# A change to a kernel

A Trainium2 kernel in raw Bass. Each change is traced through the code before it is run; then its result is given, and at the end why.

## The inputs

From the reference program:

~~~python
kernel_name = 'mk_metaformer_d4_conv_nhwc128_r4_5825f9'
~~~

The reference program's inputs, by name, type and shape:

~~~text
x: float32 [32, 16, 16, 32]
L0_conv_w_qkv: float32 [32, 384]
L0_conv_w_out: float32 [128, 32]
L0_conv_b_out: float32 [32]
L0_conv_ln_scale: float32 [32]
L0_ffn_sigma: float32 [16]
L0_ffn_phi: float32 [1024, 16]
L0_ffn_M_u: float32 [4, 3, 32, 32]
L0_ffn_M_phi_plus: float32 [4, 16, 32, 32]
L0_ffn_M_phi_minus: float32 [4, 16, 32, 32]
L0_ffn_log_weights: float32 [4]
L0_ffn_gumbel: float32 [4]
L1_conv_Wa1: float32 [32, 16]
L1_conv_ba1: float32 [16]
L1_conv_Wa2: float32 [32, 16]
L1_conv_ba2: float32 [16]
L1_conv_Wb1: float32 [32, 16]
L1_conv_bb1: float32 [16]
L1_conv_Wb2: float32 [32, 16]
L1_conv_bb2: float32 [16]
L1_conv_ln2_g: float32 [16]
L1_conv_ln2_b: float32 [16]
L1_conv_Wg: float32 [32, 32]
L1_conv_bg: float32 [32]
L1_conv_Wz: float32 [16, 32]
L1_conv_bz: float32 [32]
L1_ffn_W: float32 [32, 32]
L1_ffn_V: float32 [32, 32]
L1_ffn_gamma: float32 [32]
L1_ffn_beta: float32 [32]
L2_conv_W: float32 [9, 32, 32]
L2_ffn_gate_w: float32 [16, 32]
L2_ffn_gate_b: float32 [16]
L2_ffn_weight1: float32 [16, 33, 128]
L2_ffn_weight2: float32 [16, 129, 32]
L3_conv_W: float32 [9, 32, 32]
L3_ffn_W: float32 [32, 32]
L3_ffn_V: float32 [32, 32]
L3_ffn_gamma: float32 [32]
L3_ffn_beta: float32 [32]
~~~

## The kernel

This version passes the check below. Parts that the changes do not touch are left out, as marked.

~~~python
import math
from contextlib import ExitStack
import numpy as np
import concourse.bass as bass
from concourse import mybir
F32 = mybir.dt.float32
I32 = mybir.dt.int32
ALU = mybir.AluOpType
ACT = mybir.ActivationFunctionType
AX = mybir.AxisListType.X
P = 128
B, H, W, C = 32, 16, 16, 32
T = H * W
NQ = P // C
G = B // NQ
NT = T // NQ
CH = 4
BANK = G * T // CH
QH = NT // CH
TC = T // CH
QT = TC // 4
HEADS, DH = 4, 32
KF = 16
FRACS = 4
AR = 3
CT = 16
E, HID, TOPK = 16, 128, 8
# ... lines 28 to 35 stand in the diff
BUSY_DRAIN = 1
ACT_BD, ACT_BD_FIRST = 3, 2
RES = 8
PASS = T // RES
HALF = G // 2
STEPS = 17
LAST_RES = (STEPS - 1) % RES
# ... lines 43 to 49 left out
FILTER_ROWS = [(at + to, rows) for at in (0, 64)
               for to, rows in ((0, slice(0, KF)), (KF, slice(64, 64 + AR)), (KF + AR, slice(KF + AR, 64)))]
SPEC_ROWS = [(at + to, rows) for at in (0, 64)
             for to, rows in ((0, slice(0, KF)), (KF, slice(64, 64 + AR)), (32, slice(32, 32 + KF)))]
# ... lines 54 to 60 left out
CONSTS = [("centre", P), ("mean32", P), ("ident", P), ("quarter", P), ("ones", 1), ("par16", 8)]
# ... lines 62 to 82 left out
def build(nc, force_steps=True, **d):
    x, out = d["x"], d["out"]
    with ExitStack() as ctx:
# ... lines 86 to 92 left out
        xn = sb("xn", [P, G * T])
        xnQ = xn[:, :].rearrange("p (g t) -> p g t", g=G)
        xnH = xR[:, :, :].rearrange("p t b -> p (t b)").rearrange("p (h g w) -> p h g w", h=H, g=G)
        sq = sb("sq", [P, 2, BANK])
# ... lines 97 to 106 left out
        bank = ctx.enter_context(nc.psum_tensor("bank", [P, 8, BANK], F32))
# ... lines 108 to 115 left out
        centre = c_["centre"]
        mean32 = c_["mean32"]
        ident, ones, quarter = c_["ident"], c_["ones"], c_["quarter"]
# ... lines 119 to 173 left out
        unsettled = sb("unsettled", [1, 2], I32)
        block = ctx.enter_context(nc.Block())
        s = {}
        def S(name):
            if name not in s:
                s[name] = sem(name)
            return s[name]
# ... lines 181 to 194 left out
        def ln_at(k):
            return CH * k - (3 if k > 2 else 0)
        def norm_of(i):
            return i // CH if i < ln_at(2) + 1 else (i + 3) // CH
        def var_bank(i):
            if i == ln_at(7):
                return CH - 1
            return [2, 4, 6, 4, 6, 6, 6, 6, 6][norm_of(i)] + i % 2
# ... lines 203 to 206 left out
        def ln_centre(pe, i, src):
            pe.matmul(bank[:, centre_bank(i), :], centre, src, start=True, stop=True).then_inc(S("ln_centred"), 1)
        def ln_spread(pe, i):
            pe.wait_ge(S("ln_squared"), i + 1)
            if i >= 2:
                pe.wait_ge(S("ln_logged"), i - 1)
            pe.matmul(bank[:, var_bank(i), :], mean32, sq[:, i % 2, :], start=True, stop=True)\
                .then_inc(S("ln_var"), 1)
        def ln_pe(pe, k, src, ready, centre_of=ln_centre):
            ready(0)
            centre_of(pe, ln_at(k), src(0))
            for j in range(CH):
                if j + 1 < CH:
# ... lines 220 to 232 stand in the diff
                    at_ = 2 * (g % 2) + h
                    last = pe.matmul(bank[:, j, at_ * P:at_ * P + P], xQ[:, g, HT * h:HT * h + HT], centre,
                                     start=True, stop=True)
            last.then_inc(S("tok_centred"), 1)
        def centre_rows(pe):
            for q in range(NQ):
                for r in range(NQ):
# ... lines 240 to 251 stand in the diff
                act.wait_ge(S("ln_var"), i - 1)
            act.activation(sq[:, i % 2, :], bank[:, centre_bank(i), :], ACT.Square).then_inc(S("ln_squared"), 1)
        def ln_rstd(act, i):
            act.wait_ge(S("ln_var"), i + 1)
            if i >= 2:
                act.wait_ge(S("ln_rstd"), i - 1)
            act.activation(lnv[:, i % 2, :], bank[:, var_bank(i), :], ACT.Ln, bias=LN_EPS[norm_of(i)])\
                .then_inc(S("ln_logged"), 1)
            act.wait_ge(S("ln_logged"), i + 1)
            if i >= 2:
                act.wait_ge(S("ln_applied"), i - 1)
            act.activation(rs[:, i % 2, :], lnv[:, i % 2, :], ACT.Exp, scale=-0.5).then_inc(S("ln_rstd"), 1)
        def ln_act(act, k):
            ln_square(act, ln_at(k))
            for j in range(CH):
                if j + 1 < CH:
                    ln_square(act, ln_at(k) + j + 1)
                ln_rstd(act, ln_at(k) + j)
        def ln_dve(dve, k, apply=None):
            for j in range(CH):
                i = ln_at(k) + j
                dve.wait_ge(S("ln_rstd"), i + 1)
                if apply is None:
                    dve.tensor_tensor(flat(xn, j), bank[:, j, :], rs[:, i % 2, :], ALU.mult)\
                        .then_inc(S("ln_applied"), 1)
# ... lines 277 to 279 left out
        def cut(n):
            at[0] += n
            assert at[0] <= (9216 if at[1] is attn_scratch else 24000)
# ... lines 283 to 323 left out
        moved = cut(2)
# ... lines 325 to 329 left out
        carry = cut(H * 6 * B).rearrange("p (h w b) -> p h w b", h=H, w=6)
# ... lines 331 to 354 left out
        xs, x4 = (a.rearrange("p (r m g) -> p r m g", r=NQ, g=G) for a in (xRf, xQf))
        def four_rows(a, j):
            return a[:, :, QT * j:QT * j + QT, :]
# ... lines 358 to 366 left out
        def store_first(engine, qs):
            engine.wait_ge(S("x_early"), 2 * RES - LAST_RES - 1)
            for q in qs:
                store(engine, q, FIRST_OUT, "stored")
        def store_last(engine, qs):
            engine.wait_ge(S("x_early"), 2 * RES)
            for q in qs:
                store(engine, q, LAST_OUT, "stored")
        def pooled_to(q, par):
            return pool_[64 * par:64 * par + C, 0:E // 2, q:B:NQ].rearrange("p e g -> p g e")
        def pooled_of(q, par):
            return bank[C * q:C * q + C, 0, :].rearrange("p (g m) -> p g m", g=G)[:, :, E * q + par:E * q + E:2]
        def load_x(engine, half, qs):
            gs = slice(G // 2 * half, G // 2 * half + G // 2)
            for q in qs:
                engine.dma_start(xN[C * q:C * q + C, gs, :, :],
                                 x.rearrange("(g q) (h v) w c -> q (h v w) g c", q=NQ, v=1)
                                 [q].rearrange("(r k) g c -> r g k c", k=8)[:, gs]).then_inc(S(f"x_in{half}"), 16)
        @block.sync
        def _(sp):
            def load(name, dst, src):
                sp.dma_start(dst, src).then_inc(S(name), 16)
            load("fw_in", w_stu[:, T + 1:], d["w_stu"][:, T + 1:])
            load_x(sp, 0, (0, 1))
            load("centre_in", consts[:, 0:2 * P], d["consts"][:, 0:2 * P])
            load_x(sp, 1, (0, 1))
            load("w_attn_in", w_attn[:, :], d["w_attn"])
            load("consts_in", consts[:, 2 * P:], d["consts"][:, 2 * P:])
            for to, rows in FILTER_ROWS:
                load("w_stu_in", w_stu[to:to + rows.stop - rows.start, 0:T + 1], d["w_stu"][rows, 0:T + 1])
            sp.wait_ge(S("zeroed"), RAW_ZERO)
            for to, rows in SPEC_ROWS:
                load("w_spec_in", wm_raw[to:to + rows.stop - rows.start, :, :].rearrange("p f m -> p (f m)"), d["w_spec"][rows, :])
            load("w_fft_in", arena[:, AT_FFT:AT_FFT + N_FFT], w_fft)
            load("w_late_in", w_late[:, :], d["w_late"])
            sp.wait_ge(S("zeroed"), FILT_ZERO)
            sp.wait_ge(S("filt_sb"), C // 2)
            sp.wait_ge(S("spectra"), C)
            for n in (3, 2):
                for r in range(NQ):
                    sp.dma_start(toep[C * r:C * r + C, SEG_AT[n]:SEG_AT[n] + SEG_T[n], :],
                                 filt[C * n:C * n + C, AR - r:AR - r + SEG_T[n], :]).then_inc(S(f"toep{n}_in"), 16)
            sp.wait_ge(S("back_f"), 3)
            for par in range(2):
                load("w_moe", w1[64 * par:64 * par + C + 1, :, :],
# ... lines 412 to 418 stand in the diff
        def _(pool):
            n = [0]
            def link(ins):
                n[0] += 1
# ... lines 423 to 425 left out
            pool.sem_inc(S("zeroed"), 1)
            link(pool.memset(filt[:, 0:AR, :], 0.0))
            pool.sem_inc(S("zeroed"), 1)
            link(pool.memset(wm_raw[:, :, :], 0.0))
            pool.sem_inc(S("zeroed"), 1)
            def q_normalise(u):
                pool.wait_ge(S("q_weight"), u + 1)
                link(pool.tensor_tensor(qn[:, u % QN, :], qe[:, u % 2, :], qn[:, u % QN, :], ALU.mult))
                pool.sem_inc(S("q_norm"), 1)
            def spread_turn(m):
                pool.wait_ge(S("filt_sb"), m + 1)
                for w_ in (1, 0):
                    to = slice(0, 2 * C if w_ else P)
                    pool.tensor_copy(w_f[w_][to, m::C // 2, :, :],
                                     turned[to, w_, m % TURNS, :, :].rearrange("p k (n i) -> p k n i", i=FI))\
                        .then_inc(S("spectra"), 1)
            for u in range(U):
# ... lines 443 to 445 left out
                if u == 0:
                    pool.wait_ge(S("sig4"), 1)
                    link(pool.tensor_scalar(phi_cols[:, 0:T:2], phi_cols[:, 0:T:2], sig4[:, :], None, ALU.mult))
                    link(pool.tensor_scalar(phi_cols[:, 1:T:2], phi_cols[:, 1:T:2], odd_sig4[:, :], None, ALU.mult))
                    pool.sem_inc(S("phi_cols"), 1)
# ... lines 451 to 454 left out
                if n_ == FRACS - 1:
                    pool.sem_inc(S("wm_seg"), 1)
            pool.wait_ge(S("stu_ps"), 1)
            for par in range(2):
                link(pool.memset(b_s[:, par::2, W * (1 - par):W * (1 - par) + W], 0.0))
            pool.sem_inc(S("b_zero"), 1)
            def add_states(i):
                pool.wait_ge(S("x_early"), RES * (i + 1))
# ... lines 463 to 469 stand in the diff
            pool.wait_ge(S("x_tri"), CH)
            def guess(i):
                for h in range(2):
                    link(pool.memset(y_[:, h, RES - 1, 1:PASS + 1, :], 0.5))
                    link(pool.memset(y_[:, h, RES - 1, 0:1, :], 0.0))
                pool.sem_inc(S("y_guess"), 1)
            guess(0)
            add_states(0)
            def experts():
                pool.wait_ge(S("ln_applied"), ln_at(7))
# ... lines 480 to 482 left out
                def diagonal(j):
                    pool.wait_ge(S("moe_sum"), j + 1)
                    link(pool.tensor_scalar(share_d[:, j, :], ident, mo[:, 8 + j:9 + j], None, ALU.mult))
                    pool.sem_inc(S("share_d"), 1)
# ... lines 487 to 489 left out
            pool.wait_ge(S("x_back"), 2 * CH)
            guess(1)
        @block.tensor
        def _(pe):
            mm = pe.matmul
            def full(ps, lhsT, rhs):
                return mm(ps, lhsT, rhs, start=True, stop=True)
            def keep_busy(n, k, cols=BANK):
                for _ in range(n):
                    full(bank[:, k, 0:cols], ident, consts[:, 0:cols])
            pe.wait_ge(S("zeroed"), WVO_ZERO)
            for _ in range(BUSY_START):
                full(bank[:, 4, :], wvo[:, 0, :], wvo[:, :, :])
# ... lines 503 to 508 left out
            ln_spread(pe, 0)
            centre_x(2)
            ln_spread(pe, 1)
# ... lines 512 to 540 left out
            def filter_spectra():
# ... lines 542 to 545 left out
                full(bank[:, 5, :], phi_t[:, 0, :], f_near).then_inc(S("phi_f_ps"), 1)
            pe.wait_ge(S("w_attn_in"), 16)
            full(bank[:, 1, 0:P], wv_t, wo_bd).then_inc(S("wvo_ps"), 1)
            def attn_proj(u):
                j, q = divmod(u, NQ)
                pe.wait_ge(S("ln_applied"), j + 1)
                if u >= 1:
                    pe.wait_ge(S("k_exp"), u)
                full(bank[:, 0, :], wk[:, q, :], flat(xn, j)).then_inc(S("k_ps"), 1)
# ... lines 555 to 559 left out
            def attn_q_v(u):
# ... lines 561 to 563 left out
                full(bank[:, 2, :], wq[:, q, :], flat(xn, j)).then_inc(S("q_ps"), 1)
# ... lines 565 to 670 left out
            def segment(seg, lo, hi):
                pe.wait_ge(S(f"toep{seg}_in"), 16 * NQ)
                for m in range(hi):
                    t0 = max(lo, m)
                    last = onto(6, t0, hi, lag(seg, m), t0 - m, start=(m == 0 and seg == 3), stop=(m == hi - 1),
                                skip_group_check=True)
# ... lines 677 to 693 left out
            pe.wait_ge(S("ln_applied"), ln_at(2) + 1)
# ... lines 695 to 721 left out
            def a_columns(ms):
                for m in ms:
                    pe.wait_ge(S("ln_applied"), ln_at(LN_TRI) + TRI_ORDER.index(m // 4) + 1)
# ... lines 725 to 750 left out
            for m in range(64):
                at, part = m // 8, m % 8 // 2
                last = mm(bank[C * part:C * part + C, 4 + at // 4, (at % 4) * P:(at % 4 + 1) * P], b_s[:, m, :],
# ... lines 754 to 756 left out
            for m in range(8):
                pe.wait_ge(S("z_cols_sb"), m // 4 + 1)
                last = pe.transpose(bank[:, 4 + m // 4, (m % 4) * P:(m % 4 + 1) * P], z_cols[:, m * P:(m + 1) * P], ident)
                if m % 4 == 3:
                    last.then_inc(S("z_ps"), 1)
            full(bank[:, 6, 0:1], wz_rows, b2).then_inc(S("bz_ps"), 1)
            keep_busy(BUSY_TRI[2], 7)
            pe.wait_ge(S("bz2"), 1)
            for m in range(8):
                pe.wait_ge(S("z_n"), m // 4 + 1)
                last = pe.transpose(bank[:, 6 + m // 4, (m % 4) * P:(m % 4 + 1) * P], zn[:, m * P:(m + 1) * P],
                                    ident)
                if m % 4 == 3:
                    last.then_inc(S("z_tr"), 1)
            keep_busy(BUSY_TRI[3], 4)
# ... lines 772 to 774 left out
            for jj in range(16):
                for q in range(NQ):
                    last = full(bank[C * q:C * q + C, jj // 4, (jj % 4) * P:(jj % 4 + 1) * P], wz[:, jj % 8, :],
# ... lines 778 to 780 left out
            def wx(i, k, j):
                pe.wait_ge(S("ln_applied"), ln_at(k) + j + 1)
                full(bank[:, j, :], rwt[i], flat([xn, xm][i], j)).then_inc(S("wx_ps"), 1)
# ... lines 784 to 788 left out
            ln_spread(pe, ln_at(LN_RNN))
            centre_cols(2)
            ln_spread(pe, ln_at(LN_RNN) + 1)
            centre_cols(3)
            ln_spread(pe, ln_at(LN_RNN) + 2)
            wx(0, LN_RNN, 0)
            ln_spread(pe, ln_at(LN_RNN) + 3)
            def rnn(i, k):
                for j in range(WX_EARLY[i], CH):
# ... lines 798 to 803 stand in the diff
                full(bank[:, 5, 0:1], quarter, rst[:, 2:3]).then_inc(S("bn_var"), 1)
                keep_busy(BUSY_BN[2], 7)
                def place(s, h):
                    return bank[:, 4 + h + 2 * (s % 2), 0:PASS * HALF]
                def drive(s, h):
                    mm(place(s, h), ident, z_[:, h, s % RES, :, :], start=True, stop=False)
                pe.wait_ge(S("bn_rstd"), i + 1)
                pe.wait_ge(S("y_guess"), i + 1)
                pe.wait_ge(S("z_in"), RES * i + 1)
                for h in range(2):
                    drive(0, h)
                for s_ in range(STEPS):
                    for h in range(2):
                        if s_ > 0:
                            pe.wait_ge(S(f"step_y{i}{h}"), s_)
                        mm(place(s_, h), rvt[i], before(h, s_ % RES), start=False, stop=True)\
                            .then_inc(S(f"step_ps{i}{h}"), 1)
                        if s_ + 1 < STEPS:
# ... lines 822 to 831 stand in the diff
                    with pe.Fori(0, PASS) as n8:
                        for r in range(RES):
                            mm(bank[:, 6 + r % 2, 0:G], ident, z_[:, :, r, bass.ds(n8, 1), :], start=True, stop=False)
                            pe.wait_ge(S(f"y_step{i}"), n8 * RES + (r + 1))
                            y_at = y_[:, :, RES - 1, bass.ds(n8, 1), :] if r == 0 else y_[:, :, r - 1, bass.ds(n8 + 1, 1), :]
                            mm(bank[:, 6 + r % 2, 0:G], rvt[i], y_at, start=False, stop=True).then_inc(S(f"v_step{i}"), 1)
                    if i == 1:
                        pe.wait_ge(S("y_step1"), T + 1)
                        for r in range(RES):
                            if r >= 1:
                                pe.wait_ge(S("rows_again"), r)
                            for g in range(G):
                                to = bank[0:PASS, 4 + g // HALF, (g % HALF) * P:(g % HALF + 1) * P]
                                mm(to, y_[:, g // HALF, r, 1:PASS + 1, g % HALF], ident, start=True, stop=False)
                                last = mm(to, x4[:, r % NQ, r // NQ::2, g], ident, start=False, stop=True)
# ... lines 847 to 864 stand in the diff
                        for q in range(NQ):
                            last = full(bank[C * q:C * q + C, j, r * P:(r + 1) * P], ident[:, C * r:C * r + C],
# ... lines 867 to 872 stand in the diff
                for h in range(1, H):
                    pe.wait_ge(S("row_done"), H * i + h)
                    for w, (lo, hi) in ((1, (0, 4)), (0, (1, 4)), (2, (0, 3))):
                        last = mm(bank[:, 4 + h % 2, B * lo:B * hi], band[i][:, w, :], carry[:, h - 1, w + lo:w + hi, :],
                                  start=(w == 1), stop=(w == 2), skip_group_check=True)
                    last.then_inc(S("row_ps"), 1)
                    j, turn = h // 4 - 1, h % 4
                    if j >= 0 and turn < 2:
                        rows_back(j, (2 * turn, 2 * turn + 1))
                    elif j >= 0 and turn == 3:
# ... lines 883 to 912 stand in the diff
                                            xmQ[:, g, h * P:(h + 1) * P], ident)
                    if g % 2:
                        last.then_inc(S("xtok_ps"), 1)
                pe.wait_ge(S("xtok_a"), 1)
                keep_busy(BUSY_EXPERTS[0], 0, 2 * P)
                def turn_shares(j):
# ... lines 919 to 922 left out
                    for h in range(2):
                        to = bank[:, 4 if (j, h) == (3, 1) else 4 + j, T + h * P:T + (h + 1) * P]
                        last = full(to, pm[:, j, h * P:(h + 1) * P], share_d[:, j, :])
                    last.then_inc(S("pmt_ps"), 1)
                def pool_tokens(j):
# ... lines 928 to 934 left out
                    for g in (2 * j, 2 * j + 1):
                        for h in range(2):
                            last = mm(bank[:, 0, g * 64:(g + 1) * 64], xtok[:, g, h, :],
# ... lines 938 to 944 left out
                mm(bank[0:C, 1, :], ident[0:C, 0:C], w2b.rearrange("p (o e) -> p o e", o=1).to_broadcast([C, B, E]),
                   start=True, stop=False, skip_group_check=True)
                keep_busy(BUSY_EXPERTS[1], 3, 2 * P)
                pe.wait_ge(S("pooled"), 2)
                pe.wait_ge(S("w_moe"), 48)
                for e in range(E):
                    half = slice(64 * (e % 2), 64 * (e % 2) + C + 1)
                    last = full(bank[:, 2 + e % 2, e // 2 * 2 * B:(e // 2 + 1) * 2 * B], w1[half, e // 2, :],
                                pool_[half, e // 2:e // 2 + 2, :])
                last.then_inc(S("expert_ps"), 1)
                keep_busy(BUSY_EXPERTS[2], 0, 2 * P)
# ... lines 956 to 974 left out
        def _(act):
# ... lines 976 to 1017 left out
            def a_v(u):
# ... lines 1019 to 1021 left out
                act.activation(vo[:, u % 2, :], bank[:, 1, :], ACT.Copy).then_inc(S("v_sb"), 1)
# ... lines 1023 to 1027 left out
            def a_kn(u):
# ... lines 1029 to 1031 left out
                act.activation(kN[:, u % 2, :], bank[:, 3, :], ACT.Copy).then_inc(S("k_rows"), 1)
# ... lines 1033 to 1044 left out
            for i in range(U + 3):
# ... lines 1046 to 1050 left out
                if i == FILT_FROM - 2:
                    act.wait_ge(S("phi_t_ps"), 1)
                    act.activation(phi_t, bank[:, 4, 0:T].rearrange("p (k n) -> p k n", k=2), ACT.Copy).then_inc(S("phi_t"), 1)
# ... lines 1054 to 1079 left out
            def tok_square(j):
# ... lines 1081 to 1083 left out
                act.activation(sq_t[:, j % 2, :], bank[:, j, :], ACT.Square).then_inc(S("tok_squared"), 1)
# ... lines 1085 to 1089 left out
            def keep_spectrum(g):
                act.wait_ge(S("x_f_ps"), g + 1)
                act.activation(x_f[:, g, :, :], bank[:, DFT_BANKS[g], :].rearrange("p (q f) -> p q f", q=NQ), ACT.Copy).then_inc(S("x_f_act"), 1)
# ... lines 1093 to 1112 left out
            act.activation(r_stu, bank[:, 6, :], ACT.Copy).then_inc(S("stu_rows"), 1)
# ... lines 1114 to 1127 left out
            def blocks_of_a(gs):
                for g in gs:
                    ins = act.activation(a_bd[:, :, g, :], a_s.rearrange("p (m i) -> p m i", i=16), ACT.Copy,
# ... lines 1131 to 1143 left out
            for k in range(2):
                act.wait_ge(S("z_cols"), k + 1)
                act.activation(flat(z_cols, k), bank[:, 4 + k, :], ACT.Copy).then_inc(S("z_cols_sb"), 1)
                if k == 0:
                    lnexp()
            for k in range(2):
                act.wait_ge(S("z_c"), k + 1)
                act.activation(flat(zq, k), flat(zc, k), ACT.Square).then_inc(S("z_sq"), 1)
            for k in range(2):
                act.wait_ge(S("z_var"), k + 1)
                of_half = slice(32 * k, 32 * k + 32)
                link(act.activation(zst[:, 2, of_half], zst[:, 1, of_half], ACT.Ln, bias=LN_TOK, scale=1.0 / CT))
                act.activation(zst[:, 3, of_half], zst[:, 2, of_half], ACT.Exp, scale=-0.5).then_inc(S("z_rstd"), 1)
            for k in range(2):
                act.wait_ge(S("z_tr"), k + 1)
                act.activation(flat(zT, k), bank[:, 6 + k, :], ACT.Copy).then_inc(S("z_t"), 1)
            ln_act(act, LN_RNN)
            def rnn(i, k):
# ... lines 1162 to 1165 left out
                for s_ in range(STEPS):
                    if s_ == STEPS - 1:
                        act.wait_ge(S("y_saved"), i + 1)
                    for h in range(2):
                        act.wait_ge(S(f"step_ps{i}{h}"), s_ + 1)
                        act.activation(y_[:, h, s_ % RES, 1:PASS + 1, :],
                                       bank[:, 4 + h + 2 * (s_ % 2), 0:PASS * HALF].rearrange("p (n g) -> p n g", g=HALF),
                                       ACT.Sigmoid).then_inc(S(f"step_y{i}{h}"), 1)
                if i == 1:
# ... lines 1175 to 1180 stand in the diff
                    act.wait_ge(S("x_early"), RES * (i + 1))
                    if i == 0:
                        sigmoids()
                    act.sem_inc(S(f"y_step{i}"), 1)
                    with act.Fori(0, PASS) as n8:
                        for r in range(RES):
                            act.wait_ge(S(f"v_step{i}"), n8 * RES + (r + 1))
                            act.activation(y_[:, :, r, bass.ds(n8 + 1, 1), :],
                                           bank[:, 6 + r % 2, 0:G].rearrange("p (h n g) -> p h n g", h=2, n=1),
                                           ACT.Sigmoid).then_inc(S(f"y_step{i}"), 1)
# ... lines 1191 to 1196 stand in the diff
                            act.wait_ge(S("sums_again"), r + 1)
                            for h in range(2):
                                for q in range(NQ):
                                    last = act.activation(
                                        xN[C * q:C * q + C, HALF * h:HALF * h + HALF, r, :],
                                        bank[0:PASS, 4 + h, :].rearrange("p (g m) -> p g m", g=HALF)[:, :, C * q:C * q + C],
                                        ACT.Copy)
                            last.then_inc(S("rows_again"), 1)
                        act.wait_ge(S("rows_again"), RES)
# ... lines 1206 to 1219 stand in the diff
                               bias=mo[:, 52 + j:53 + j], accum_out=mo[:, 4 + j:5 + j]).then_inc(S("moe_exp"), 1)
            def expert_tokens(j):
                act.wait_ge(S("xtok_ps"), j + 1)
                act.activation(xtok[:, 2 * j:2 * j + 2].rearrange("p g h n -> p (g h n)"), bank[:, j, :], ACT.Copy)\
                    .then_inc(S("xtok_a"), 1)
            def expert_pmt(j, h=2):
                act.wait_ge(S("pmt_ps"), j + 1)
                act.activation(pmt[:, j, 0:h, :].rearrange("p h n -> p (h n)"), bank[:, 4 + j, T:T + h * P], ACT.Copy)\
# ... lines 1228 to 1241 left out
            for q in range(2):
                for par in range(2):
                    last = act.activation(pooled_to(q, par), pooled_of(q, par), ACT.Copy)
            last.then_inc(S("pooled"), 1)
            act.wait_ge(S("expert_ps"), HID_PS)
# ... lines 1247 to 1254 stand in the diff
        def _(dve):
            n = [0]
            def link(ins):
                n[0] += 1
# ... lines 1259 to 1265 left out
            def fraction_choice():
                dve.wait_ge(S("fw_exp"), 1)
                link(dve.reciprocal(fw[:, 2, 2:3], fw[:, 2, 1:2]))
                link(dve.tensor_scalar(fw[:, 3, :], fw[:, 1, :], fw[:, 2, 2:3], None, ALU.mult))
# ... lines 1270 to 1280 left out
            for g in range(G):
                if g == G // 2:
                    fraction_weights()
                if g % (G // 2) == 0:
                    dve.wait_ge(S(f"x_in{g // (G // 2)}"), 16 * NQ)
# ... lines 1286 to 1288 left out
            def apply_x(j):
                dve.wait_ge(S("ln_rstd"), j + 1)
                dve.tensor_tensor(flat(xn, j), bank[:, centre_bank(j), :], rs[:, j % 2, :], ALU.mult)\
                    .then_inc(S("ln_applied"), 1)
# ... lines 1293 to 1317 left out
            def v_ctx(u):
# ... lines 1319 to 1323 left out
                dve.tensor_tensor(cwt[:, u % (2 * NQ), :, :], bank[:, 6, 0:2 * C].rearrange("p (g c) -> p g c", g=2), rz,
                                  ALU.mult).then_inc(S("ctx_sb"), 1)
# ... lines 1326 to 1339 left out
            def attn_apply(j, i):
                dve.tensor_tensor(flat(xn, j), bank[:, j, :], rs[:, i % 2, :], ALU.mult).then_inc(S("ln_applied"), 1)
                dve.wait_ge(S("ln_applied"), i + 1)
                dve.scalar_tensor_tensor(out=flat(xQf, j), in0=flat(xn, j), scalar=lnsc,
                                         in1=flat(xQf, j), op0=ALU.mult, op1=ALU.add).then_inc(S("x_attn"), 1)
# ... lines 1345 to 1348 left out
            def tok_apply(j):
                dve.wait_ge(S("tok_rstd"), j + 1)
                r_ = tst[:, 2, 16 * j:16 * j + 16].rearrange("p (m o) -> p m o", o=1).to_broadcast([P, 16, C])
                dve.tensor_tensor(x_tok[:, 2 * j:2 * j + 2, :, :].rearrange("p g h (q c) -> p (g h q) c", c=C),
                                  bank[:, j, :].rearrange("p (m c) -> p m c", c=C), r_, ALU.mult).then_inc(S("x_tok"), 1)
# ... lines 1354 to 1356 left out
            def rows_apply():
                i = ln_at(2)
                dve.wait_ge(S("ln_rstd"), i + 1)
                dve.tensor_tensor(xn[:, 0:BANK].rearrange("p (n q g) -> p q g n", q=NQ, g=G),
                                  bank[:, CH, :].rearrange("p (q g n) -> p q g n", q=NQ, g=G),
                                  rs[:, i % 2, :].rearrange("p (q g n) -> p q g n", q=NQ, g=G), ALU.mult)\
                    .then_inc(S("ln_applied"), 1)
            for j in range(CH):
                dve.wait_ge(S("ln_rstd"), CH + j + 1)
# ... lines 1366 to 1396 left out
            def twice(j, i):
# ... lines 1398 to 1401 left out
                last.then_inc(S("ln_applied"), 1)
            def normalise(p):
                dve.wait_ge(S("ln_rstd"), ln_at(LN_TRI) + p + 1)
# ... lines 1405 to 1418 left out
            for k in range(2):
# ... lines 1420 to 1425 left out
                dve.tensor_tensor((b_in if k else a_in).rearrange("p (m c) -> p m c", c=CT), pre4[:, :, 0:CT], pre4[:, :, CT:2 * CT],
                                  ALU.mult).then_inc(S(["a_in", "b_in"][k]), 1)
# ... lines 1428 to 1451 left out
            dve.tensor_scalar(wz[:, :, :], wz[:, :, :], g2, None, ALU.mult).then_inc(S("wz_g"), 1)
# ... lines 1453 to 1459 left out
            def add_triangle(k):
                dve.wait_ge(S("tri_ps"), k + 1)
                xc = grid_cols(xQf, k)
                link(dve.scalar_tensor_tensor(out=flat(upd, k), in0=bank[:, k, :], scalar=bz2[:, :], in1=flat(gate, k),
                                              op0=ALU.add, op1=ALU.mult))
                dve.tensor_tensor(xc, xc, flat(upd, k).rearrange("p (j n) -> p n j", j=4), ALU.add)\
                    .then_inc(S("x_tri"), 1)
            def normalise_cols(k):
                n = ln_at(LN_RNN) + k
                dve.wait_ge(S("ln_rstd"), n + 1)
                dve.tensor_tensor(flat(xn, k), bank[:, k, :], rs[:, n % 2, :], ALU.mult).then_inc(S("ln_applied"), 1)
# ... lines 1471 to 1481 left out
            def rnn(i, k):
# ... lines 1483 to 1488 left out
                dve.scalar_tensor_tensor(out=rst[:, 2:3], in0=rst[:, 1:2], scalar=rst[:, 1:2], in1=mv[:, 1:2],
                                         op0=ALU.mult, op1=ALU.add).then_inc(S("bn_var_in"), 1)
                link(dve.tensor_copy(rst[:, 0:1], bank[:, 4, 0:1]))
                dve.wait_ge(S("bn_rstd"), i + 1)
                link(dve.tensor_tensor(rst[:, 7:8], rst[:, 6:7], rgam[i], ALU.mult))
                link(dve.scalar_tensor_tensor(out=rst[:, 9:10], in0=rst[:, 7:8], scalar=rst[:, 0:1], in1=rbet[i],
                                              op0=ALU.mult, op1=ALU.subtract))
                for r in range(RES):
                    for h in range(2):
# ... lines 1498 to 1500 left out
                        else:
                            wx_r = bank[:, 0:CH, :].rearrange("p k (a n two g) -> p k a n two g", a=NQ, two=2, g=G)[:, :, r % NQ, :, r // NQ, HALF * h:HALF * h + HALF]
                            z_r = z_[:, h, r, :, :].rearrange("p (k n) g -> p k n g", k=CH)
# ... lines 1504 to 1509 stand in the diff
                        link(last)
                def add_rows(r):
                    for h in range(2):
# ... lines 1513 to 1515 left out
                    dve.tensor_tensor(xN[:, :, r, :], xN[:, :, r, :], yT[:, r % 2, :, :], ALU.add).then_inc(S("x_early"), 1)
                def add_state(r):
                    if i == 0:
                        dve.tensor_tensor(*state_sum(r), ALU.add).then_inc(S("x_early"), 1)
                    else:
                        add_rows(r)
                for s_ in range(STEPS - RES - 1, STEPS):
                    for h in range(2):
                        dve.wait_ge(S(f"step_y{i}{h}"), s_ + 1)
# ... lines 1525 to 1531 stand in the diff
                link(dve.tensor_reduce(out=moved[:, 0:1], in_=y_old.rearrange("p h n g -> p (h n g)"), axis=AX, op=ALU.max,
# ... lines 1533 to 1548 stand in the diff
                                      bank[:, j, :].rearrange("p (r n) -> p r n", r=NQ),
                                      four_rows([xs, x4][i], j).rearrange("p r n g -> p r (n g)"), ALU.add)\
                        .then_inc(S("x_back"), 1)
                def normalise(j):
                    n = ln_at(k + 1) + j
                    dve.wait_ge(S("ln_rstd"), n + 1)
                    if i == 0:
                        to = tokens(xmQ, j).rearrange("p g (n r) -> p r n g", r=NQ)
                        of, by = (a.rearrange("p (r n g) -> p r n g", r=NQ, g=G) for a in (bank[:, j, :], rs[:, n % 2, :]))
                    else:
                        to, of, by = flat(xm, j), bank[:, j, :], rs[:, n % 2, :]
                    dve.tensor_tensor(to, of, by, ALU.mult).then_inc(S("ln_applied"), 1)
                for h in range(1, H):
                    dve.wait_ge(S("row_ps"), (H - 1) * i + h)
                    dve.scalar_tensor_tensor(out=carry[:, h, 1:5, :],
                                             in0=bank[:, 4 + h % 2, 0:P].rearrange("p (w b) -> p w b", b=B), scalar=0.0,
                                             in1=xn[:, h * P:(h + 1) * P].rearrange("p (w b) -> p w b", b=B),
                                             op0=ALU.max, op1=ALU.add).then_inc(S("row_done"), 1)
                    if h in (5, 9, 13):
                        add_back(h // 4 - 1)
                    if h in APPLY_AT:
                        ln_apply_rows(dve, k, APPLY_AT.index(h) + 1)
                        dve.wait_ge(S("ln_applied"), ln_at(k) + APPLY_AT.index(h) + 2)
# ... lines 1572 to 1578 stand in the diff
                normalise(3)
            def experts():
                def top(j):
                    return mo[:, 16 + 8 * j:24 + 8 * j]
# ... lines 1583 to 1594 left out
                def expert_pick(j):
                    dve.wait_ge(S("moe_rep"), j + 1)
                    dve.scalar_tensor_tensor(out=pm[:, j, :], in0=rep[:, j, :], scalar=LOWEST, in1=ex[:, j, :],
                                             op0=ALU.is_equal, op1=ALU.mult).then_inc(S("pm"), 1)
# ... lines 1599 to 1611 left out
                for j in range(CH - 1, -1, -1):
                    last = dve.tensor_scalar(moM[:, j, :], moM[:, 0, :], mo[:, 8 + j:9 + j], None, ALU.mult)
# ... lines 1614 to 1625 left out
                for half in range(2):
                    js = slice(2 * half, 2 * half + 2)
                    dve.tensor_tensor(moD[:, js, :, :],
                                      moB[:, js, :].rearrange("p j (m o) -> p j m o", m=1).to_broadcast([P, 2, 4, C]),
# ... lines 1630 to 1635 stand in the diff
                        new = bank[:, 4:8, half * T + TC * j:half * T + TC * j + TC].rearrange("p b (n r) -> p r n b", r=NQ)
                        dve.tensor_tensor(x_, x_, new, ALU.add).then_inc(S("x_moe"), 1)
            rnn(0, 4)
            scan(0, 5)
            experts()
            scan(1, 7)
            rnn(1, 8)
def lay_out(x, **w):
# ... lines 1644 to 1668 left out
    mean = blocks(np.full((C, C), 1.0 / C, f))
    consts = {"centre": blocks(np.eye(C, dtype=f) - f(1.0 / C)), "mean32": mean, "ident": eye,
              "quarter": np.tile(np.eye(C, dtype=f) / NQ, (NQ, NQ)), "ones": np.ones((P, 1), f),
              "par16": np.kron(np.eye(8, dtype=f), np.ones((16, 1), f))}
# ... lines 1673 to 1693 left out
    for i, (cell, scan) in enumerate((("L1_ffn_", "L2_conv_W"), ("L3_ffn_", "L3_conv_W"))):
# ... lines 1695 to 1723 left out
~~~

## The check

Each version is built for the chip and then run in the instruction-level simulator with its race detector on. The run must end, and the outputs must be finite and agree with the reference within bounds. A version can fail by a data race, a semaphore race, a deadlock, NaN or inf, wrong values, a read of memory that it has not written, or a refusal by the build. The simulator fills memory that was never written with NaN and refuses most reads of bytes that still belong to an earlier tile.

## Change 1, to the kernel above

~~~diff
--- before.py
+++ after.py
@@ -28,8 +28,8 @@
 TAPS = 9
 LN_CONV, LN_TOK = 1e-6, 1e-5
 BUSY = {2: 2, 3: 6, 4: 1, 5: 1, 7: 0}
-BUSY_ATTN, BUSY_TRI, BUSY_SCAN, BUSY_LOGITS = 4, (2, 2, 3, 1), 3, 2
-BUSY_ROW, BUSY_START, BUSY_BACK = 1, 3, 1
+BUSY_ATTN, BUSY_TRI, BUSY_LOGITS = 4, (2, 2, 3, 1), 2
+BUSY_ROW, BUSY_START = 1, 3
 BUSY_EXPERTS = (1, 2, 1, 3)
 WX_EARLY = [1, 2]
 SCALE_FROM, FILT_FROM, FILT_TWICE = 1, 5, 5
@@ -220,13 +220,15 @@
                     ready(j + 1)
                     centre_of(pe, ln_at(k) + j + 1, src(j + 1))
                 ln_spread(pe, ln_at(k) + j)
-        def centre_four(pe, k, j, src, qs):
+        def centre_four(pe, k, j, src, qs, signal=True):
             for q in qs:
                 for r in range(NQ):
                     last = pe.matmul(bank[C * r:C * r + C, j, q * P:q * P + P], centre[:, C * q:C * q + C],
                                      src[:, r, QT * j:QT * j + QT, :], start=True, stop=True)
-            if qs[-1] == NQ - 1:
+            if signal and qs[-1] == NQ - 1:
                 last.then_inc(S("ln_centred"), 1)
+        def back_bank(i):
+            return [0, 4][i]
         def centre_tok(pe, j):
             for g in (2 * j, 2 * j + 1):
                 for h in range(2):
@@ -240,12 +242,17 @@
                     last = pe.matmul(bank[C * r:C * r + C, CH, q * P:q * P + P], centre[:, C * q:C * q + C],
                                      xQ[:, :, r:TC:NQ], start=True, stop=True)
             last.then_inc(S("ln_centred"), 1)
-        def ln_apply_rows(dve, k, j):
+        def ln_apply_rows(dve, k, j, first_row=None):
             i = ln_at(k) + j
             dve.wait_ge(S("ln_rstd"), i + 1)
             to = flat(xn, j).rearrange("p (n q g) -> p q n g", q=NQ, g=G)
             of, by = (a.rearrange("p (q n g) -> p q n g", q=NQ, g=G) for a in (bank[:, j, :], rs[:, i % 2, :]))
-            dve.tensor_tensor(to, of, by, ALU.mult).then_inc(S("ln_applied"), 1)
+            rest = slice(0, QT)
+            if first_row is not None:
+                dve.tensor_tensor(first_row.rearrange("p w (q g) -> p q w g", q=NQ), of[:, :, 0:NQ, :], by[:, :, 0:NQ, :],
+                                  ALU.mult).then_inc(S("row_done"), 1)
+                rest = slice(NQ, QT)
+            dve.tensor_tensor(to[:, :, rest, :], of[:, :, rest, :], by[:, :, rest, :], ALU.mult).then_inc(S("ln_applied"), 1)
         def ln_square(act, i):
             act.wait_ge(S("ln_centred"), i + 1)
             if i >= 2:
@@ -412,7 +419,7 @@
                      d["w1"].rearrange("(e two) d h -> two d e h", two=2)[par])
             load("w_moe", w2[:, :, :], d["w2"][:, 0:HID, :].rearrange("e h o -> h e o"))
             store_first(sp, (0, 1))
-            sp.wait_ge(S("y_final"), 2)
+            sp.wait_ge(S("y_final"), 1)
             store_last(sp, (0, 1))
             sp.wait_ge(S("stored"), 16 * 2 * NQ)
         @block.gpsimd
@@ -463,7 +470,7 @@
                 pool.wait_ge(S("verdict"), i + 1)
                 by_steps = pool.value_load(unsettled[0:1, i:i + 1], min_val=0, max_val=1)
                 with pool.If(by_steps != 0):
-                    pool.wait_ge(S("y_final"), i + 1)
+                    pool.wait_ge(S(f"y_step{i}"), T + 1)
                     for r in range(RES):
                         pool.tensor_tensor(*state_sum(r), ALU.add).then_inc(S(f"x_again{i}"), 1)
                         pool.wait_ge(S(f"x_again{i}"), r + 1)
@@ -798,6 +805,8 @@
                     wx(i, k, j)
                 keep_busy(BUSY_BN[0], 7)
                 pe.wait_ge(S("bn_mean_in"), i + 1)
+                if i == 1:
+                    pe.wait_ge(S("x_back"), 2 * CH)
                 full(bank[:, 4, 0:1], quarter, mv[:, 0:1]).then_inc(S("bn_mean"), 1)
                 keep_busy(BUSY_BN[1], 7)
                 pe.wait_ge(S("bn_var_in"), i + 1)
@@ -822,10 +831,14 @@
                             if s_ + 1 < RES:
                                 pe.wait_ge(S("z_in"), RES * i + s_ + 2)
                             drive(s_ + 1, h)
+                if i == 0:
+                    pe.wait_ge(S("x_early"), RES)
+                    centre_four(pe, k + 1, 0, xs, range(NQ))
                 pe.wait_ge(S("settled_rows"), i + 1)
-                full(bank[0:1, 0, 0:1], moved[:, 1:2], ones[:, 0:1]).then_inc(S("settled_sum"), 1)
+                full(bank[0:1, 3, 0:1], moved[:, 1:2], ones[:, 0:1]).then_inc(S("settled_sum"), 1)
                 if i == 0:
-                    keep_busy(BUSY[5], 4)
+                    centre_four(pe, k + 1, 1, xs, range(0, 2))
+                    ln_spread(pe, ln_at(k + 1))
                 pe.wait_ge(S("verdict"), i + 1)
                 by_steps = pe.value_load(unsettled[0:1, i:i + 1], min_val=0, max_val=1)
                 with pe.If(by_steps != 0):
@@ -847,18 +860,22 @@
                             last.then_inc(S("sums_again"), 1)
                     if i == 0:
                         pe.wait_ge(S("x_again0"), RES)
+                        centre_four(pe, k + 1, 0, xs, range(NQ), signal=False)
+                        centre_four(pe, k + 1, 1, xs, range(0, 2))
+                        full(bank[0:1, 3, 0:1], moved[:, 1:2], ones[:, 0:1]).then_inc(S("v_step0"), 1)
+                        pe.wait_ge(S("y_step0"), T + 2)
+                        full(bank[:, var_bank(ln_at(k + 1)), :], mean32, sq[:, ln_at(k + 1) % 2, :]).then_inc(S("v_step0"), 1)
             def scan(i, k):
                 x_in = [xs, x4][i]
-                if i == 0:
-                    pe.wait_ge(S("x_early"), RES)
                 def centre_at(j, qs=range(NQ)):
                     if i == 1:
                         pe.wait_ge(S("x_moe"), 2 * j + 2)
                     centre_four(pe, k, j, x_in, qs)
-                centre_at(0)
-                keep_busy(BUSY_SCAN, 2, 2 * P)
-                ln_spread(pe, ln_at(k))
-                centre_at(1)
+                if i == 1:
+                    centre_at(0)
+                    centre_at(1, range(0, 2))
+                    ln_spread(pe, ln_at(k))
+                centre_at(1, range(2, NQ))
                 centre_at(2)
                 def rows_back(j, rs_):
                     for r in rs_:
@@ -867,6 +884,12 @@
                                         carry[:, 4 * j:4 * j + 4, 1:5, G * q:G * q + G])
                     if rs_[-1] == NQ - 1:
                         last.then_inc(S("back_ps"), 1)
+                def last_rows(to, by):
+                    for r in range(NQ):
+                        for q in range(NQ):
+                            last = mm(bank[C * q:C * q + C, to, r * P:(r + 1) * P], by[:, C * r:C * r + C],
+                                      carry[:, H - NQ:H, 1:5, G * q:G * q + G], start=False, stop=True, skip_group_check=True)
+                    return last
                 def centre_next(j):
                     pe.wait_ge(S("x_back"), CH * i + j + 1)
                     ln_centre(pe, ln_at(k + 1) + j, four_rows(x4, j))
@@ -883,30 +906,34 @@
                         centre_next(j)
                     elif j >= 1:
                         ln_spread(pe, ln_at(k + 1) + j - 1)
+                        if j == 2:
+                            mm(bank[:, 3, :], centre, four_rows(x_in, 3), start=True, stop=False, skip_group_check=True)
                     elif h == 2:
                         pe.wait_ge(S("ln_logged"), ln_at(k) + 1)
                         centre_at(3)
                     else:
                         ln_spread(pe, ln_at(k) + (h + 1) // 2)
                 pe.wait_ge(S("row_done"), H * (i + 1))
-                rows_back(CH - 1, range(NQ))
+                last_rows(3, centre).then_inc(S("ln_centred"), 1)
                 ln_spread(pe, ln_at(k + 1) + 2)
-                centre_next(3)
                 if i == 0:
-                    keep_busy(BUSY_BACK, 4)
-                else:
+                    pe.wait_ge(S("ln_applied"), ln_at(k + 1) + 1)
+                mm(bank[:, back_bank(i), :], ident, four_rows(x_in, 3), start=True, stop=False, skip_group_check=True)
+                ln_spread(pe, ln_at(k + 1) + 3)
+                last_rows(back_bank(i), ident).then_inc(S("back_ps"), 1)
+                if i == 1:
                     wx(1, k + 1, 0)
-                ln_spread(pe, ln_at(k + 1) + 3)
                 if i == 1:
                     wx(1, k + 1, 1)
                 else:
-                    keep_busy(BUSY_LOGITS, 4)
+                    keep_busy(BUSY_LOGITS, 5)
             def experts():
                 pe.wait_ge(S("ln_applied"), ln_at(7))
                 for j in range(4):
                     for gg in range(2):
                         last = full(bank[64 * gg:64 * gg + 64, 4 + j, 0:T], gwc, xmQ[:, 2 * j + gg, :])
                     last.then_inc(S("gate_l"), 1)
+                pe.wait_ge(S("x_back"), CH)
                 for g in range(G):
                     for h in range(2):
                         last = pe.transpose(bank[:, g // 2, (2 * (g % 2) + h) * P:(2 * (g % 2) + h + 1) * P],
@@ -1175,6 +1202,7 @@
                     store_first(act, (2, 3))
                 else:
                     lnexp()
+                    ln_square(act, ln_at(k + 1))
                 act.wait_ge(S("verdict"), i + 1)
                 by_steps = act.value_load(unsettled[0:1, i:i + 1], min_val=0, max_val=1)
                 with act.If(by_steps != 0):
@@ -1191,6 +1219,9 @@
                     act.wait_ge(S(f"y_step{i}"), T + 1)
                     if i == 0:
                         lnexp()
+                        act.wait_ge(S("v_step0"), T + 1)
+                        act.activation(sq[:, ln_at(k + 1) % 2, :], bank[:, 0, :], ACT.Square).then_inc(S("y_step0"), 1)
+                        act.wait_ge(S("v_step0"), T + 2)
                     else:
                         act.wait_ge(S("stored"), 16 * NQ)
                         for r in range(RES):
@@ -1206,14 +1237,25 @@
                         for q in range(NQ):
                             store(act, q, FIRST_OUT, "stored_again")
                         act.wait_ge(S("stored_again"), 16 * NQ)
-                act.sem_inc(S("y_final"), 1)
-            def ln_rows(k):
+                if i == 1:
+                    act.sem_inc(S("y_final"), 1)
+            def scan(i, k):
                 for j in range(CH):
-                    ln_square(act, ln_at(k) + j)
+                    if i or j:
+                        ln_square(act, ln_at(k) + j)
                     ln_rstd(act, ln_at(k) + j)
+                for j in range(2):
+                    ln_square(act, ln_at(k + 1) + j)
+                    ln_rstd(act, ln_at(k + 1) + j)
+                for j in (2, 3):
+                    ln_square(act, ln_at(k + 1) + j)
+                for j in (2, 3):
+                    ln_rstd(act, ln_at(k + 1) + j)
+                act.wait_ge(S("back_ps"), CH * (i + 1))
+                act.activation(four_rows(x4, 3), bank[:, back_bank(i), :].rearrange("p (r n g) -> p r n g", r=NQ, g=G), ACT.Copy)\
+                    .then_inc(S("x_back"), 1)
             rnn(0, 4)
-            ln_rows(5)
-            ln_rows(6)
+            scan(0, 5)
             def expert_exp(j):
                 act.wait_ge(S("moe_max"), j + 1)
                 act.activation(ex[:, j, :], bank[:, 4 + j, 0:T], ACT.Exp,
@@ -1247,8 +1289,7 @@
             act.activation(hid[:, :, :, :], bank[:, 2:4, :].rearrange("p two (e k b) -> p two e k b", k=2, b=B)[:, :, :, 0, :], ACT.Gelu)\
                 .then_inc(S("hid"), 1)
             lnexp()
-            ln_rows(7)
-            ln_rows(8)
+            scan(1, 7)
             rnn(1, 8)
             store_last(act, (2, 3))
         @block.vector
@@ -1504,6 +1545,7 @@
                         last = dve.tensor_scalar(z_r, wx_r, rst[:, 7:8], rst[:, 9:10], ALU.mult, ALU.subtract)
                     last.then_inc(S("z_in"), 1)
                 if i == 1:
+                    dve.wait_ge(S("x_back"), 2 * CH)
                     for g in range(G):
                         for two in range(2):
                             last = dve.transpose(xN[:, g, NQ * two:NQ * two + NQ, :], x4[:, :, two::2, g])
@@ -1525,7 +1567,7 @@
                     if s_ == STEPS - RES - 1:
                         dve.tensor_copy(y_old[:, :, :, :], y_[:, :, s_ % RES, 1:PASS + 1, :]).then_inc(S("y_saved"), 1)
                         dve.wait_ge(S("y_saved"), i + 1)
-                    elif s_ < STEPS - 2 or (i == 1 and s_ == STEPS - 2):
+                    elif s_ < STEPS - 1 or i == 0:
                         add_state(s_ % RES)
                 last = (STEPS - 1) % RES
                 link(dve.tensor_tensor(y_old[:, :, :, :], y_[:, :, last, 1:PASS + 1, :], y_old[:, :, :, :], ALU.subtract))
@@ -1533,16 +1575,14 @@
                                        apply_absolute_value=True))
                 dve.tensor_scalar(moved[:, 1:2], moved[:, 0:1], -1.0 if force_steps else SETTLED, None,
                                   ALU.is_le).then_inc(S("settled_rows"), 1)
-                if i == 0:
-                    add_state((last - 1) % RES)
                 dve.wait_ge(S("settled_sum"), i + 1)
-                dve.tensor_scalar(unsettled[0:1, i:i + 1], bank[0:1, 0, 0:1], P - 0.5, None, ALU.is_lt)\
+                dve.tensor_scalar(unsettled[0:1, i:i + 1], bank[0:1, 3, 0:1], P - 0.5, None, ALU.is_lt)\
                     .then_inc(S("verdict"), 1)
-                add_state(last)
+                if i == 1:
+                    add_state(last)
             def scan(i, k):
-                ln_apply_rows(dve, k, 0)
+                ln_apply_rows(dve, k, 0, carry[:, 0, 1:5, :])
                 dve.wait_ge(S("ln_applied"), ln_at(k) + 1)
-                dve.tensor_copy(carry[:, 0, 1:5, :], xn[:, 0:P].rearrange("p (w b) -> p w b", b=B)).then_inc(S("row_done"), 1)
                 def add_back(j):
                     dve.wait_ge(S("back_ps"), CH * i + j + 1)
                     dve.tensor_tensor(four_rows(x4, j).rearrange("p r n g -> p r (n g)"),
@@ -1572,7 +1612,6 @@
                     if h == 12:
                         normalise(0)
                 normalise(1)
-                add_back(3)
                 normalise(2)
                 if i == 1:
                     statistics(1, 0)
@@ -1630,6 +1669,7 @@
                                       moM[:, js, :].rearrange("p j (m o) -> p j m o", o=1).to_broadcast([P, 2, 4, C]),
                                       ALU.mult).then_inc(S("eo_bd"), 1)
                 dve.wait_ge(S("moe_ps"), 4)
+                dve.wait_ge(S("x_back"), CH)
                 for j in range(CH):
                     for half in range(2):
                         x_ = four_rows(x4, j)[:, :, :, 4 * half:4 * half + 4]
~~~

### Trace

1. The hunks in order.
- Constants: `BUSY_SCAN` and `BUSY_BACK` go.
- `centre_four` gains `signal`; `back_bank(i)` is 0 or 4.
- `ln_apply_rows` can write row 0 into `carry[:, 0, 1:5, :]` with `row_done`, and tokens 4..15 of each quarter into `xn`.
- SP waits `y_final` 1. Pool waits `y_step{i}` T+1.
- PE `rnn`: `x_back` wait for i=1; early centring for i=0 (banks 0, 1); `settled_sum` moves to bank 3; early variance; the forced branch recomputes these.
- PE `scan`: split `centre_at(1)`; `last_rows` accumulates into bank 3 and the back bank. `experts` waits `x_back` 4.
- ACT: early square, branch square, new `scan` that writes x4 quarter 3. `y_final` only for i=1.
- DVE: all eight adds before the verdict for i=0, `add_back(3)` gone, new `x_back` waits.

2. Early centring, i=0. `ln_at(5)` = 17. The DVE loop runs s_ = 8..16, saves at 8 and adds at 9..16, so residues 1..7 then 0: `x_early` reaches 8. PE waits 8 before reading `xs`. Banks 0..3 were last read for `z_in`, which the steps waited on. Does the variance hit a step bank? `var_bank(17)` = 6+1 = 7. Bank 7 was last read at step 15; `x_early` 8 follows `step_y` 17 of both halves, so ACT has finished there. For i=1 the adds at 9..15 come first and the last after the verdict, giving 15 for `store_first` as required.

3. Early square. `ln_square(17)` waits `ln_centred` 18 and `ln_var` 16, reads bank 0 and writes `sq[:, 1]`. Meanwhile PE writes bank 3 and bank 1. DVE reads bank 3 after `settled_sum`, and PE's following matmuls touch banks 1 and 7. No bank has two engines on it.

4. Forced branch, i=0. The loop writes banks 6 and 7, destroying the variance. `v_step0` reaches 256 after the loop and `y_step0` reaches 257 (one `sem_inc` and 256 activations). Pool waits 257, so the states are final; PE's earlier reads of `xs` precede `v_step0`, on which ACT's last activation waited. Pool may therefore overwrite `xs`. PE waits `x_again0` 8, rewrites bank 0 and half of bank 1, and raises `v_step0` to 257. ACT waits 257, squares bank 0, and raises `y_step0` to 258. PE waits 258 and writes bank 7 with `v_step0` 258; ACT waits 258 before leaving. The recomputed variance is thus ordered before `ln_rstd(17)`, though `ln_var` 18 was met earlier. Could PE rewrite bank 0 under the first square? `ln_spread(17)` waited `ln_squared` 18, which closes it. The recomputation neither adds to nor omits an LN count. TensorE matmuls finish in program order, as the Trainium skill's TensorE page says, so the increment on the small bank-3 matmul covers the centring.

5. `y_final`. Only i=1 now increments it, and SP waits for 1. DVE cannot start scan 0 before ACT leaves the branch, since it waits `ln_rstd` 18. That also orders Pool's `xs` writes, through `x_again0`, PE and ACT.

6. Row 0. `of` is [p, q, n, g] with n 0..3 selected; `carry` row 0 viewed as `p q w g` is [P,4,4,8], the same order as the former first 128 columns of `xn`. Rows 1..15 read `xn[:, h*P:]`, so the unwritten first 128 columns are not read there. `row_done` still starts at 16i+1, and DVE waits `ln_applied` before row 1.

7. Split centring. Only `range(2, NQ)` ends at q=3 and signals, so `ln_centred` gets one increment for quarter 1. For i=1, `var_bank(25)` is 3; `centre_at(3)` waits `ln_logged` 26 at h=2, so the variance has been read.

8. Bank 3 accumulator. h=14 has j=2, turn 2: after the spread, the full-bank `start=True` matmul. `row_done` 16i+14 means rows 0..13 are done. Row 12 needs quarter 3 of `xn`, so the DVE read of bank 3 with its `ln_applied` wait precedes it (`APPLY_AT` itself is left out). `centre_next(2)` at h=15 belongs to quarter 2. Does `last_rows` add? The Trainium skill's PSUM page gives addition where the bit is set; the first matmul set all columns in all four quadrants, and no `start=True` touches bank 3 between. The 16 pieces cover quadrant q, columns 128r, with `carry` offset by Gq, matching `rows_back`. `centre` is block diagonal and symmetric, so the sum is centre(x + back), what the old `centre_next(3)` formed.

9. Back bank. i=0: bank 0 is rewritten after `ln_applied` 22, the DVE read of normalise(0). i=1: bank 4 held row 14, consumed by `row_done` 32. ACT reads it after `back_ps` 4 or 8. For i=0 `keep_busy` uses bank 5, whose row 15 is consumed; experts write bank 0 only after `x_back` 4. For i=1 `bn_mean` writes bank 4 after `x_back` 8, while `wx` uses banks 0 and 1.

10. Deadlock test, norm 6 (21..24). ACT does square/rstd 21, square/rstd 22, square 23, square 24, rstd 23, rstd 24. Square 24 needs `ln_centred` 25, hence all rows, and `ln_var` 23 from h=14. DVE's rows need only earlier statistics, and normalise(0) at h=12 needs rstd 21. PE's spread 23 needs square 23; spread 24 needs square 24 and log 22. Rstd 24 needs `ln_applied` 23 from normalise(1). No cycle; norm 8 is the same shifted by 8.

11. `x_back` has two incrementing engines. Could ACT's fourth arrive before DVE's third? `back_ps` 4 follows `centre_next(2)`, which waited `x_back` 3. Could DVE's fifth precede ACT's fourth? DVE waits 4 in experts. In scan 1 the eighth likewise follows the seventh. Each wait has one determined set of increments.

12. x4 quarter 3. ACT writes after PE's `four_rows(x_in, 3)` reads. DVE's MoE add waits `x_back` 4 and its transposes wait 8. Pool's `guess(1)` waits 8, after PE's last read of `carry`. Arena placements of `y_` and `xm` are left out; nothing printed shows an overlap with the moved reads.

13. Forecast: no fault is found. The riskiest new access is the branch's rewrite of banks 0 and 7 with counts already raised; `act.wait_ge(S("v_step0"), T + 2)` closes it. The remaining doubt lies in unprinted arena overlaps and `centre_bank`.

Verdict before the run: it passes the check (chance of passing: 83 in 100).

### Result

The version passed the check.

## Why change 1 passed

A near version failed with a data race:

~~~text
PsumBankConflict: PSUM bank conflict (core 0): PE WRITE(bank) and the earlier Activation READ(bank) both use PSUM bank 4, partitions 0-31, and nothing orders them: the earlier instruction is Activation instruction #556 and engine PE is only synchronized with Activation instructions through #555.
Prior Instruction I-4298 : ACT Activation wait:S[back_ps]>=4 out=[dt.float32@xQ_set+384:[[2048, 128], [512, 4], [1, 128]]] in=[dt.float32@bank_set+2048:[[4096, 128], [1, 512]], 0, 1, 0] func=ActivationFunctionType.Copy  update:S[x_back]++1
[cut]
~~~

From that version to this one:

~~~diff
--- before.py
+++ after.py
@@ -228,4 +228,6 @@
             if signal and qs[-1] == NQ - 1:
                 last.then_inc(S("ln_centred"), 1)
+        def back_bank(i):
+            return [0, 4][i]
         def centre_tok(pe, j):
             for g in (2 * j, 2 * j + 1):
@@ -915,7 +917,9 @@
                 last_rows(3, centre).then_inc(S("ln_centred"), 1)
                 ln_spread(pe, ln_at(k + 1) + 2)
-                mm(bank[:, 4, :], ident, four_rows(x_in, 3), start=True, stop=False, skip_group_check=True)
+                if i == 0:
+                    pe.wait_ge(S("ln_applied"), ln_at(k + 1) + 1)
+                mm(bank[:, back_bank(i), :], ident, four_rows(x_in, 3), start=True, stop=False, skip_group_check=True)
                 ln_spread(pe, ln_at(k + 1) + 3)
-                last_rows(4, ident).then_inc(S("back_ps"), 1)
+                last_rows(back_bank(i), ident).then_inc(S("back_ps"), 1)
                 if i == 1:
                     wx(1, k + 1, 0)
@@ -930,4 +934,5 @@
                         last = full(bank[64 * gg:64 * gg + 64, 4 + j, 0:T], gwc, xmQ[:, 2 * j + gg, :])
                     last.then_inc(S("gate_l"), 1)
+                pe.wait_ge(S("x_back"), CH)
                 for g in range(G):
                     for h in range(2):
@@ -1248,5 +1253,5 @@
                     ln_rstd(act, ln_at(k + 1) + j)
                 act.wait_ge(S("back_ps"), CH * (i + 1))
-                act.activation(four_rows(x4, 3), bank[:, 4, :].rearrange("p (r n g) -> p r n g", r=NQ, g=G), ACT.Copy)\
+                act.activation(four_rows(x4, 3), bank[:, back_bank(i), :].rearrange("p (r n g) -> p r n g", r=NQ, g=G), ACT.Copy)\
                     .then_inc(S("x_back"), 1)
             rnn(0, 4)
~~~

The easiest place to break is the bank holding quarter 3 of scan 0's output. ACT now reads that bank in its copy with `act.wait_ge(S("back_ps"), CH * (i + 1))`, while PE runs on into `experts()`. There `gate_l` matmuls write `bank[64 * gg:64 * gg + 64, 4 + j, 0:T]`, so bank 4 at j=0, held only by `ln_applied` 25, which does not cover ACT's last copy.

The near version used bank 4 for both scans. Its message names the ACT copy waiting `back_ps` 4 and a PE write of bank 4, partitions 0-31; that PE write is likely the first gate matmul.

Here `back_bank(0)` is 0. Entry to bank 0 is guarded by `pe.wait_ge(S("ln_applied"), ln_at(k + 1) + 1)`, which is 22, DVE's read in normalise(0). Exit is guarded by `pe.wait_ge(S("x_back"), CH)` before the transposes that write bank 0. In scan 1, bank 4 remains, but `bn_mean` writes it only after `x_back` 8, and `wx` uses banks 0 and 1.

The deciding rule is in the message: two engines' accesses to one bank and quadrant must be ordered. The Trainium skill's PSUM page agrees and calls an overlap a hardware error.

The trace in hindsight. The forecast was right. Step 9 decided it: it closes bank 0 by `ln_applied` 22 on entry and `x_back` 4 on exit, and bank 4 in scan 1 by `x_back` 8. It does not spell out that the gate matmuls write bank 4 unguarded by `x_back`, the reason for the two banks. Step 13 ranked the forced branch's rewrite as riskier, where the near run shows the back bank broke. The recounts hold: `v_step0` 257 and 258, `ln_at(6)` 21, `store_first` at 15. The pass settles the doubts about arena overlaps and `centre_bank` for the check; steps 8 and 12 leaned on left-out `APPLY_AT` and arena placement.

To carry over. When a PSUM evacuation moves to another engine, list the next writer of that bank on PE and find a wait that covers the new reader; a semaphore whose awaited count can be reached before that read ends, as `ln_applied` 25 can here, does not.
